# A change to a kernel

A Trainium2 kernel in Tile for eight cores. Each change is traced through the code before it is run; then its result is given, and at the end why.

## The inputs

From the reference program:

~~~python
kernel_name = 'mk_adj_seq_d1_adj_r2_a7f8b7'
~~~

The reference program's inputs, by name, type and shape, before any split over the cores:

~~~text
x: bfloat16 [8, 1024, 256]
adj: bfloat16 [8, 1024, 1024]
L0_gnn_Wq: bfloat16 [256, 256]
L0_gnn_bq: bfloat16 [256]
L0_gnn_Wk: bfloat16 [256, 256]
L0_gnn_bk: bfloat16 [256]
L0_gnn_Wv: bfloat16 [256, 256]
L0_gnn_bv: bfloat16 [256]
L0_gnn_Wo: bfloat16 [256, 256]
L0_gnn_bo: bfloat16 [256]
L0_gnn_gamma: bfloat16 [256]
L0_gnn_beta: bfloat16 [256]
~~~

## The kernel

This version passes the check below.

~~~python
import math
import concourse.bass as bass
from concourse import mybir
from concourse.libnrt import ArmIdentity, PhysicalAddress, get_dma_mask_from_physical
from concourse.masks import make_identity
BF = mybir.dt.bfloat16
F32 = mybir.dt.float32
AF = mybir.ActivationFunctionType
OP = mybir.AluOpType
N, D, H, DK = 1024, 256, 8, 32
NT = N // 128
CH = [(0, 2), (2, 2), (4, 2), (6, 1), (7, 1)]
SCALE = 1.0 / math.sqrt(DK)
SAFE, DOWN = 28.0, 2.0**-54
LOGICAL = [ArmIdentity(k, n=128).logical for k in range(128)]
def input_shard_spec():
    b = ("core_a", "core_b", "hbm")
    return {"x": (b, None, None), "adj": (b, None, None)}
def kernel(tc, ins, outs):
    nc = tc.nc
    x, adj, out = ins["x"][:, :, :], ins["adj"][:, :, :], outs[0][:, :, :]
    W = {k: ins["L0_gnn_W" + k][:, :] for k in "qkvo"}
    B = {k: ins["L0_gnn_b" + k][:] for k in "qkvo"}
    with (
        tc.tile_pool(name="const", bufs=1) as cp,
        tc.tile_pool(name="work", bufs=7) as wp,
        tc.tile_pool(name="small", bufs=4) as sp,
        tc.tile_pool(name="ps_s", bufs=3, space=bass.MemoryType.PSUM) as ps_s,
        tc.tile_pool(name="ps_o", bufs=1, space=bass.MemoryType.PSUM) as ps_o,
        tc.tile_pool(name="ps_m", bufs=1, space=bass.MemoryType.PSUM) as ps_m,
    ):
        ident = cp.tile([128, 128], BF, name="ident")
        make_identity(nc, ident[:])
        xr = x[0].rearrange("(p t) d -> p t d", t=NT)
        ar = adj[0].rearrange("(p t) k -> p t k", t=NT)
        xs = [cp.tile([128, 2, D], BF, name=f"xs{i}") for i in range(4)]
        wn = {k: cp.tile([128, 2, D], BF, name=f"wn_{k}") for k in "qkvo"}
        adjn = cp.tile([128, NT, N], BF, name="adjn")
        bqk = cp.tile([4, 128], BF, name="bqk")
        bv2 = cp.tile([2, 128], BF, name="bv2")
        bo = cp.tile([1, D], BF, name="bo")
        gb = cp.tile([128, 2, D], BF, name="gb")
        def load_x(eng, i):
            eng.dma_start(xs[i][:], xr[:, 2 * i : 2 * i + 2, :])
        def load_w(eng, k):
            eng.dma_start(wn[k][:], W[k].rearrange("(a p) d -> p a d", p=128))
        def load_adj(eng, c):
            t0, nt = CH[c]
            eng.dma_start(adjn[:, t0 : t0 + nt, :], ar[:, t0 : t0 + nt, :])
        load_x(nc.sync, 0)
        nc.scalar.dma_start(wn["k"][:, 0, :], W["k"][0:128, :])
        nc.sync.dma_start(wn["q"][:, 0, :], W["q"][0:128, :])
        nc.sync.dma_start(bqk[0:2, :], B["q"].rearrange("(g p) -> g p", p=128))
        nc.scalar.dma_start(bqk[2:4, :], B["k"].rearrange("(g p) -> g p", p=128))
        load_x(nc.sync, 1)
        load_x(nc.sync, 2)
        load_x(nc.sync, 3)
        load_w(nc.sync, "v")
        load_adj(nc.sync, 0)
        nc.sync.dma_start(wn["k"][:, 1, :], W["k"][128:256, :])
        nc.sync.dma_start(wn["q"][:, 1, :], W["q"][128:256, :])
        load_adj(nc.sync, 1)
        load_w(nc.sync, "o")
        nc.sync.dma_start(bv2[:], B["v"].rearrange("(g p) -> g p", p=128))
        nc.sync.dma_start(bo[:], B["o"].unsqueeze(0))
        nc.sync.dma_start(gb[:, 0, :], ins["L0_gnn_gamma"][:].unsqueeze(0).to_broadcast([128, D]))
        nc.sync.dma_start(gb[:, 1, :], ins["L0_gnn_beta"][:].unsqueeze(0).to_broadcast([128, D]))
        for c in range(2, len(CH)):
            load_adj(nc.sync, c)
        one = cp.tile([128, 128], BF, name="one")
        nc.vector.memset(one[:], 1.0)
        mhalf = cp.tile([128, 2], F32, name="mhalf")
        nc.vector.memset(mhalf[:], -0.5)
        heads = cp.tile([128, 4], BF, name="heads")
        nc.vector.memset(heads[:], 0.0)
        for h in range(4):
            nc.vector.memset(heads[h * DK : (h + 1) * DK, h : h + 1], 1.0)
        heads_f = cp.tile([128, 4], F32, name="heads_f")
        nc.vector.tensor_copy(heads_f[:], heads[:])
        warm = sp.tile([128, 1], F32, name="warm")
        nc.scalar.activation(warm[:], mhalf[:, 0:1], AF.Exp)
        wT = {k: cp.tile([128, 2, D], BF, name=f"wT_{k}") for k in "qkvo"}
        xT = cp.tile([128, 2, N], BF, name="xT")
        qT = cp.tile([128, 2, N], BF, name="qT")
        kT = cp.tile([128, 2, N], BF, name="kT")
        v_sb = cp.tile([128, NT, H, DK + 1], BF, name="v_sb")
        nc.vector.memset(v_sb[:, :, :, DK : DK + 1], 1.0)
        adjT = [cp.tile([128, NT, nt, 128], BF, name=f"adjT{c}") for c, (_, nt) in enumerate(CH)]
        bT = cp.tile([128, 4], F32, name="bT")
        bvT = cp.tile([128, 2], BF, name="bvT")
        brow = cp.tile([128, D], BF, name="brow")
        nc.gpsimd.memset(brow[:], 0.0)
        row0 = cp.tile([128, 128], BF, name="row0")
        nc.gpsimd.memset(row0[:], 0.0)
        nc.gpsimd.memset(row0[0:1, :], 1.0)
        onat = [cp.tile([128, 2, nt, 2, 128], BF, name=f"onat{c}") for c, (_, nt) in enumerate(CH)]
        oT = [cp.tile([128, 2, nt * 128], BF, name=f"oT{c}") for c, (_, nt) in enumerate(CH)]
        sq = cp.tile([128, 2, N], BF, name="sq")
        mx = cp.tile([128, 2], BF, name="mx")
        safe = cp.tile([1, 1], mybir.dt.int32, name="safe")
        ysb = [cp.tile([128, nt, D], BF, name=f"ysb{c}") for c, (_, nt) in enumerate(CH)]
        SETS = [[range(1, 8)] if c < len(CH) - 3 else [range(1, 4), range(4, 8)] for c in range(len(CH))]
        recv = [
            [cp.tile([128, len(rs), nt * D], BF, name=f"recv{c}_{i}") for i, rs in enumerate(SETS[c])]
            for c, (_, nt) in enumerate(CH)
        ]
        outv = out.rearrange("r (p t) d -> p r t d", t=NT)
        ET = mybir.EngineType
        ENGS = [ET.PE, ET.DVE, ET.Activation, ET.Pool, ET.SP]
        S_, V_ = nc.scalar, nc.vector
        LAST = len(CH) - 1
        fins = {}
        def ps(pool, shape, dt):
            if pool == "s":
                return ps_s.tile(shape, dt, name="s_ps", tag="s")
            if pool == "o":
                return ps_o.tile(shape, dt, name="o_ps", tag="o")
            return ps_m.tile(shape, dt, name="m_ps", tag="m")
        def evict(eng, dst, src, bias=None):
            if eng is nc.scalar:
                if bias is None:
                    nc.scalar.copy(dst, src)
                else:
                    nc.scalar.activation(dst, src, AF.Identity, bias=bias)
            elif bias is None:
                nc.vector.tensor_copy(dst, src)
            else:
                nc.vector.tensor_scalar(dst, src, bias, None, op0=OP.add)
        def w_mm(pt, k, gs):
            for a in range(2):
                for n, g in enumerate(gs):
                    nc.tensor.transpose(
                        pt[:, a, n * 128 : (n + 1) * 128], wn[k][:, g, a * 128 : (a + 1) * 128], ident[:]
                    )
        def x_mm(pt, i):
            for a in range(2):
                for j in range(2):
                    nc.tensor.transpose(
                        pt[:, a, j * 128 : (j + 1) * 128], xs[i][:, j, a * 128 : (a + 1) * 128], ident[:]
                    )
        def proj_mm(pp, k, g, i):
            for a in range(2):
                nc.tensor.matmul(
                    pp, wT[k][:, a, g * 128 : (g + 1) * 128], xT[:, a, i * 256 : (i + 1) * 256], start=(a == 0), stop=(a == 1)
                )
        def w_step(k, pool="m"):
            pt = ps(pool, [128, 2, 256], BF)
            w_mm(pt, k, [0, 1])
            return lambda: evict(V_, wT[k][:], pt[:])
        def wkq1_step():
            pt = ps("m", [128, 2, 2, 128], BF)
            w_mm(pt[:, 0], "k", [1])
            w_mm(pt[:, 1], "q", [1])
            def ev():
                evict(V_, wT["k"][:, :, 128:256], pt[:, 0])
                evict(V_, wT["q"][:, :, 128:256], pt[:, 1])
            return ev
        def p_step(k, g, pairs, pool="m", eng=V_):
            pp = ps(pool, [128, len(pairs) * 256], F32)
            for n, i in enumerate(pairs):
                proj_mm(pp[:, n * 256 : (n + 1) * 256], k, g, i)
            dst = (kT if k == "k" else qT)[:, g, pairs[0] * 256 : (pairs[-1] + 1) * 256]
            col = (2 if k == "k" else 0) + g
            return lambda: evict(eng, dst, pp[:], bias=bT[:, col : col + 1])
        def q1_step():
            pp = ps("m", [128, 2, 256], F32)
            for g in range(2):
                proj_mm(pp[:, g, :], "q", g, 1)
            def ev():
                for g in range(2):
                    evict(V_, qT[:, g, 256:512], pp[:, g, :], bias=bT[:, g : g + 1])
            return ev
        def v_step(i, pool="m"):
            pp = ps(pool, [128, 2, D], F32)
            for j in range(2):
                for a in range(2):
                    nc.tensor.matmul(
                        pp[:, j, :], xT[:, a, (2 * i + j) * 128 : (2 * i + j + 1) * 128], wT["v"][:, a, :],
                        start=(a == 0), stop=(a == 1),
                    )
            return lambda: evict(
                V_, v_sb[:, 2 * i : 2 * i + 2, :, 0:DK], pp[:].rearrange("p t (h d) -> p t h d", h=H)
            )
        def bvT_step(pool="m"):
            pt = ps(pool, [128, 2], BF)
            nc.tensor.transpose(pt[:], bv2[:], ident[0:2, 0:2])
            return lambda: nc.vector.tensor_copy(bvT[:], pt[:])
        def brow_step():
            pb = ps("m", [1, D], F32)
            for a in range(2):
                nc.tensor.matmul(pb[:], bvT[:, a : a + 1], wT["o"][:, a, :], start=(a == 0), stop=False)
            nc.tensor.matmul(pb[:], one[0:1, 0:1], bo[:], start=False, stop=True)
            return lambda: evict(V_, brow[0:1, :], pb[:])
        def adj_step(c, hf, pool="m"):
            nt = CH[c][1]
            nj = 8 // nt
            pt = ps(pool, [128, nj, nt, 128], BF)
            t0 = CH[c][0]
            src = adjn[:, t0 : t0 + nt, :].rearrange("p t (k j) -> p t j k", j=NT)
            for j in range(nj):
                for t in range(nt):
                    nc.tensor.transpose(pt[:, j, t, :], src[:, t, hf * nj + j, :], ident[:])
            return lambda: nc.vector.tensor_scalar(
                adjT[c][:, hf * nj : hf * nj + nj, :, :], pt[:], 1e-8, DOWN, op0=OP.max, op1=OP.mult
            )
        def o_step(c, gs, pool="m", eng=V_):
            nt = CH[c][1]
            pt = ps(pool, [128, len(gs), nt, 128], BF)
            for n, g in enumerate(gs):
                for t in range(nt):
                    nc.tensor.transpose(pt[:, n, t, :], onat[c][:, bass.ds(ok[0], 1), t, g, :].squeeze(1), ident[:])
            return lambda: evict(
                eng, oT[c][:, gs[0] : gs[-1] + 1, :], pt[:].rearrange("p g t q -> p g (t q)")
            )
        ok = [None]
        def sq_step(k, g):
            src = qT if k == "q" else kT
            nc.vector.tensor_tensor(sq[:, g, :], src[:, g, :], src[:, g, :], op=OP.mult)
        def norm_step(k):
            pn = ps("m", [128, 2, NT, 4], F32)
            for g in range(2):
                for t in range(NT):
                    nc.tensor.matmul(
                        pn[:, g, t, :], sq[:, g, t * 128 : (t + 1) * 128], heads[:], start=True, stop=True
                    )
            j = "qk".index(k)
            return lambda: nc.vector.tensor_reduce(
                mx[:, j : j + 1], pn[:].rearrange("p g t h -> p (g t h)"), axis=mybir.AxisListType.X, op=OP.max
            )
        def flag_step():
            pf = ps("m", [1, 2, 128], F32)
            for j in range(2):
                nc.tensor.matmul(pf[:, j, :], mx[:, j : j + 1], ident[:], start=True, stop=True)
            def ev():
                m2 = sp.tile([1, 2], F32, name="m2")
                nc.vector.tensor_reduce(m2[:], pf[:], axis=mybir.AxisListType.X, op=OP.max)
                pr = sp.tile([1, 1], F32, name="pr")
                nc.vector.tensor_tensor(pr[:], m2[:, 0:1], m2[:, 1:2], op=OP.mult)
                nc.vector.tensor_scalar(safe[:], pr[:], (SAFE / SCALE) ** 2, None, op0=OP.is_le)
            return ev
        def guarded():
            ok[0] = nc.values_load(safe[0:1, 0:1], engines=ENGS, min_val=0, max_val=1,
                                   skip_runtime_bounds_check_because="is_le gives 0 or 1")
            with tc.If(ok[0] == 0):
                true_max()
        def true_max():
            la = cp.tile([128, N], F32, name="la")
            lg = cp.tile([128, N], F32, name="lg")
            qh = cp.tile([128, 128], BF, name="qh")
            pq = cp.tile([128, NT, 128], BF, name="pq")
            pqT = cp.tile([128, NT, 128], BF, name="pqT")
            st = cp.tile([128, 4], F32, name="sm")
            res = cp.tile([128, NT, D], BF, name="res")
            with tc.For_i(0, NT, 1) as t:
                nc.vector.tensor_scalar(
                    la[:].rearrange("p (j k) -> p j k", j=NT),
                    adjn[:, bass.ds(t, 1), :].squeeze(1).rearrange("p (k j) -> p j k", j=NT),
                    1e-8, None, op0=OP.max,
                )
                nc.scalar.activation(la[:], la[:], AF.Ln)
                with tc.For_i(0, 2, 1) as g, tc.For_i(0, 4, 1) as r:
                    nc.vector.tensor_scalar(
                        qh[:], qT[:, bass.ds(g, 1), bass.ds(t * 128, 128)].squeeze(1), heads_f[:, bass.ds(r, 1)], None,
                        op0=OP.mult,
                    )
                    for hf in range(2):
                        sc = ps("m", [128, 512], F32)
                        nc.tensor.matmul(
                            sc[:], qh[:], kT[:, bass.ds(g, 1), hf * 512 : (hf + 1) * 512].squeeze(1), start=True, stop=True
                        )
                        nc.vector.scalar_tensor_tensor(
                            lg[:, hf * 512 : (hf + 1) * 512], sc[:], SCALE, la[:, hf * 512 : (hf + 1) * 512],
                            op0=OP.mult, op1=OP.add,
                        )
                    nc.vector.tensor_reduce(st[:, 0:1], lg[:], axis=mybir.AxisListType.X, op=OP.max)
                    nc.vector.tensor_scalar(st[:, 1:2], st[:, 0:1], -1.0, None, op0=OP.mult)
                    nc.scalar.activation(
                        pq[:].rearrange("p j k -> p (j k)"), lg[:], AF.Exp, bias=st[:, 1:2], accum_out=st[:, 2:3]
                    )
                    nc.vector.reciprocal(st[:, 3:4], st[:, 2:3])
                    pt = ps("m", [128, NT, 128], BF)
                    for j in range(NT):
                        nc.tensor.transpose(pt[:, j, :], pq[:, j, :], ident[:])
                    nc.vector.tensor_copy(pqT[:], pt[:])
                    po = ps("m", [128, DK], F32)
                    for j in range(NT):
                        nc.tensor.matmul(
                            po[:], pqT[:, j, :], v_sb[:, j, bass.ds(g * 4 + r, 1), 0:DK].squeeze(1),
                            start=(j == 0), stop=(j == NT - 1),
                        )
                    nc.vector.tensor_scalar(
                        res[:, bass.ds(t, 1), bass.ds((g * 4 + r) * DK, DK)].squeeze(1), po[:], st[:, 3:4], None,
                        op0=OP.mult,
                    )
            for c, (t0, nt) in enumerate(CH):
                nc.vector.tensor_copy(
                    onat[c][:, 0].rearrange("p t g d -> p t (g d)"), res[:, t0 : t0 + nt, :]
                )
            nc.scalar.activation(st[:, 0:1], st[:, 1:2], AF.Exp)
        pys = {}
        def y_res(c, pool="m"):
            t0, nt = CH[c]
            py = pys[c] = ps(pool, [128, nt, D], F32)
            for t in range(nt):
                tt = t0 + t
                nc.tensor.matmul(py[:, t, :], ident[:], xs[tt // 2][:, tt % 2, :], start=(t == 0), stop=False,
                                 skip_group_check=True)
                nc.tensor.matmul(py[:, t, :], row0[:], brow[:], start=False, stop=False, skip_group_check=True)
        def y_proj(c, gs):
            nt = CH[c][1]
            for t in range(nt):
                for g in gs:
                    nc.tensor.matmul(
                        pys[c][:, t, :], oT[c][:, g, t * 128 : (t + 1) * 128], wT["o"][:, g, :],
                        start=False, stop=(g == 1), skip_group_check=True,
                    )
        lns, pows = {}, {}
        def ln_a(c):
            nt = CH[c][1]
            st = sp.tile([128, nt, 6], F32, name="st")
            lns[c] = st
            for t in range(nt):
                nc.vector.bn_stats(st[:, t, :], pys[c][:, t, :])
        def ln_b(c):
            nt = CH[c][1]
            py, st = pys[c], lns[c]
            mv = sp.tile([128, nt, 2], F32, name="mv")
            rs = sp.tile([128, nt], F32, name="rs")
            z = sp.tile([128, nt, D], F32, name="z", bufs=2)
            for t in range(nt):
                nc.vector.bn_aggr(mv[:, t, :], st[:, t, :])
            nc.vector.tensor_scalar(rs[:], mv[:, :, 1], 1e-5, None, op0=OP.add)
            pows[c] = lambda: nc.gpsimd.tensor_tensor(rs[:], rs[:], mhalf[:, 0:nt], op=OP.pow)
            for t in range(nt):
                nc.vector.scalar_tensor_tensor(
                    z[:, t, :], py[:, t, :], mv[:, t, 0:1], gb[:, 0, :], op0=OP.subtract, op1=OP.mult
                )
            def fin():
                for t in range(nt):
                    nc.vector.scalar_tensor_tensor(
                        ysb[c][:, t, :], z[:, t, :], rs[:, t : t + 1], gb[:, 1, :], op0=OP.mult, op1=OP.add
                    )
            fins[c] = fin
        def ln_act(c):
            py = pys[c][:, 0, :]
            nm = sp.tile([128, 1], F32, name="nm")
            ss = sp.tile([128, 1], F32, name="ss")
            rs = sp.tile([128, 1], F32, name="rs1")
            z = sp.tile([128, D], F32, name="z1", bufs=1)
            junk = [sp.tile([128, D], F32, name=f"junk{i}", bufs=1) for i in range(2)]
            nc.scalar.activation(junk[0][:], py, AF.Identity, scale=-1.0 / D, accum_out=nm[:])
            nc.scalar.activation(junk[1][:], py, AF.Square, bias=nm[:], accum_out=ss[:])
            nc.gpsimd.tensor_scalar(rs[:], ss[:], 1.0 / D, 1e-5, op0=OP.mult, op1=OP.add)
            nc.gpsimd.tensor_tensor(rs[:], rs[:], mhalf[:, 0:1], op=OP.pow)
            def fin():
                nc.vector.scalar_tensor_tensor(z[:], py, nm[:], gb[:, 0, :], op0=OP.add, op1=OP.mult)
                nc.vector.scalar_tensor_tensor(ysb[c][:, 0, :], z[:], rs[:], gb[:, 1, :], op0=OP.mult, op1=OP.add)
            fins[c] = fin
        with tc.collective(
            replica_groups=[list(range(8))], shared_outs=[r[:] for rc in recv for r in rc], sems=sum(map(len, SETS))
        ) as cc:
            def exchange(c):
                t0, nt = CH[c]
                for arm in tc.SwitchCoreId([mybir.EngineType.Pool, mybir.EngineType.SP], n=128):
                    me = arm.logical % 8
                    base = int(arm) // 8 * 8
                    zero = next(PhysicalAddress.from_phys(k) for k in range(base, base + 8) if LOGICAL[k] % 8 == 0)
                    sem0 = sum(len(rs) for rs in SETS[:c])
                    if me:
                        i = next(i for i, rs in enumerate(SETS[c]) if me in rs)
                        cc.remote_dma(
                            recv[c][i][:, me - SETS[c][i][0], :],
                            ysb[c][:].rearrange("p t d -> p (t d)"),
                            remote_sem=cc.sems[sem0 + i],
                            pid=zero.pnc,
                            routing_id=zero.rid,
                            dma_engine_mask=get_dma_mask_from_physical(arm.pa.phys, zero.phys),
                        )
                    else:
                        if c == 0:
                            cc.wait_entry_barrier(synchronizes=[recv[0][0][:]])
                        nc.sync.dma_start(outv[:, 0, t0 : t0 + nt, :], ysb[c][:])
                        for i, rs in enumerate(SETS[c]):
                            total = sum(
                                bin(get_dma_mask_from_physical(k, zero.phys)).count("1")
                                for k in range(base, base + 8)
                                if LOGICAL[k] % 8 in rs
                            )
                            cc.wait_inc(cc.sems[sem0 + i], total, acquire=[recv[c][i][:]])
                            nc.sync.dma_start(
                                outv[:, rs[0] : rs[-1] + 1, t0 : t0 + nt, :],
                                recv[c][i][:].rearrange("p r (t d) -> p r t d", t=nt),
                            )
            bats = []
            for c, (t0, nt) in enumerate(CH):
                for g in range(2):
                    nb = 2 * nt
                    bats += [(c, g, i, nb) for i in range(nb)]
            n = len(bats)
            sps, pes, pms, ops = {}, {}, {}, {}
            fill = [None]
            def score(b):
                c, g, i, nb = bats[b]
                t0, nt = CH[c]
                nk = NT // nb
                s = [ps("s", [128, 2, nk, nt * 128], F32) for _ in range(2)]
                for k2 in range(nk):
                    kt = i * nk + k2
                    for h in range(4):
                        r = h * DK
                        nc.tensor.matmul(
                            s[h // 2][:, h % 2, k2, :],
                            kT[r : r + DK, g, kt * 128 : (kt + 1) * 128],
                            qT[r : r + DK, g, t0 * 128 : (t0 + nt) * 128],
                            start=True,
                            stop=True,
                        )
                sps[b] = s
            def soft(b):
                pes[b] = wp.tile([128, 4, 512], BF, name="pe")
                s = sps.pop(b)
                for lo, hi in [(0, 2), (2, 4)] if b < n - 1 else [(0, 2), (2, 3), (3, 4)]:
                    pr = lo // 2
                    nc.scalar.activation(
                        pes[b][:, lo:hi, :],
                        s[pr][:, lo - 2 * pr : hi - 2 * pr].rearrange("p h k q -> p h (k q)"),
                        AF.Exp,
                        scale=SCALE,
                    )
            def mask(b, eng, lo, hi):
                c, g, i, nb = bats[b]
                nt = CH[c][1]
                nk = NT // nb
                if b not in pms:
                    pms[b] = wp.tile([128, 4, nk, nt * 128], BF, name="pm", bufs=10)
                eng.tensor_tensor(
                    pms[b][:, lo:hi].rearrange("p h k q -> p h (k q)"),
                    pes[b][:, lo:hi, :],
                    adjT[c][:, i * nk : (i + 1) * nk, :, :]
                    .rearrange("p k t q -> p (k t q)")
                    .unsqueeze(1)
                    .to_broadcast([128, hi - lo, 512]),
                    op=OP.mult,
                )
            def pv(b, pool="o", keep=0):
                c, g, i, nb = bats[b]
                nt = CH[c][1]
                nk = NT // nb
                if i == 0:
                    full = ps(pool, [128, 512], F32)
                    ops[c, g] = full[:, 0 : nt * 4 * (DK + 1)].rearrange("p (t h d) -> p t h d", t=nt, h=4)
                    fill[0] = full
                o, pm = ops[c, g], pms[b]
                def hold():
                    for _ in range(keep):
                        nc.tensor.matmul(
                            fill[0][:, 384:512], ident[:], ident[:], start=False, stop=False, skip_group_check=True
                        )
                if i == nb - 1:
                    hold()
                for h in range(4):
                    for k2 in range(nk):
                        kt = i * nk + k2
                        for t in range(nt):
                            nc.tensor.matmul(
                                o[:, t, h, :],
                                pm[:, h, k2, t * 128 : (t + 1) * 128],
                                v_sb[:, kt, g * 4 + h, :],
                                start=(i == 0 and k2 == 0 and h == 0 and t == 0),
                                stop=(i == nb - 1 and k2 == nk - 1 and h == 3 and t == nt - 1),
                                skip_group_check=True,
                            )
                if i < nb - 1:
                    hold()
            def norm(b):
                c, g, i, nb = bats[b]
                nt = CH[c][1]
                if i == nb - 1:
                    o = ops[c, g]
                    rc = sp.tile([128, nt, 4, 1], F32, name="rc")
                    nc.vector.reciprocal(rc[:], o[:, :, :, DK : DK + 1])
                    nc.vector.tensor_tensor(
                        onat[c][:, 1, :, g, :].rearrange("p t (h d) -> p t h d", h=4),
                        o[:, :, :, 0:DK],
                        rc[:].to_broadcast([128, nt, 4, DK]),
                        op=OP.mult,
                    )
            with tc.manual_schedule(engines={ET.PE, ET.DVE, ET.Activation, ET.Pool}):
                wu = ps("m", [128, 512], F32)
                for _ in range(19):
                    nc.tensor.matmul(wu[:, 0:128], one[:], one[:], start=True, stop=True)
                x0 = ps("s", [128, 2, 256], BF)
                x_mm(x0, 0)
                evict(V_, xT[:, :, 0:256], x0[:])
                wk0 = ps("s", [128, 2, 128], BF)
                w_mm(wk0, "k", [0])
                evict(S_, wT["k"][:, :, 0:128], wk0[:])
                wq0 = ps("s", [128, 2, 128], BF)
                w_mm(wq0, "q", [0])
                evict(V_, wT["q"][:, :, 0:128], wq0[:])
                bp = ps("m", [128, 4], BF)
                nc.tensor.transpose(bp[:], bqk[:], ident[0:4, 0:4])
                nc.vector.tensor_copy(bT[:], bp[:])
                kp = ps("s", [128, 256], F32)
                proj_mm(kp[:], "k", 0, 0)
                qp = ps("s", [128, 256], F32)
                proj_mm(qp[:], "q", 0, 0)
                evict(V_, kT[:, 0, 0:256], kp[:], bias=bT[:, 2:3])
                evict(S_, qT[:, 0, 0:256], qp[:], bias=bT[:, 0:1])
                x1 = ps("o", [128, 2, 256], BF)
                x_mm(x1, 1)
                evict(V_, xT[:, :, 256:512], x1[:])
                score(0)
                p_step("k", 0, [1])()
                x2 = ps("o", [128, 2, 512], BF)
                x_mm(x2[:, :, 0:256], 2)
                x_mm(x2[:, :, 256:512], 3)
                evict(V_, xT[:, :, 512:1024], x2[:])
                A, C, D1, D2, D3, X = {}, {}, {}, {}, {}, {}
                def put(d, w, f):
                    d.setdefault(w, []).append(f)
                def step2(w, f, first=False):
                    put(C, w, lambda: D1.setdefault(w + 1, []).insert(0 if first else len(D1.get(w + 1, [])), f()))
                put(A, 0, lambda: p_step("k", 0, [2, 3], "o"))
                put(C, 0, lambda: adj_step(0, 0))
                put(A, 1, wkq1_step)
                put(C, 1, lambda: adj_step(0, 1, "o"))
                put(A, 2, lambda: p_step("k", 1, [0, 1]))
                put(A, 2, lambda: p_step("q", 1, [0], "o"))
                step2(3, lambda: p_step("k", 1, [2, 3], "o"))
                put(A, 3, lambda: w_step("v"))
                step2(3, lambda: v_step(0))
                step2(4, lambda: v_step(1, "o"))
                step2(5, q1_step)
                step2(5, lambda: v_step(2, "o"))
                step2(6, lambda: adj_step(1, 0))
                step2(6, lambda: v_step(3, "o"))
                step2(7, lambda: adj_step(1, 1))
                step2(4, lambda: w_step("o"))
                step2(7, lambda: bvT_step("o"), first=True)
                step2(8, brow_step)
                put(D2, 8, lambda: sq_step("k", 0))
                step2(9, lambda: p_step("q", 0, [2, 3]))
                put(D2, 9, lambda: sq_step("k", 1))
                step2(10, lambda: p_step("q", 1, [2, 3]))
                step2(11, lambda: norm_step("k"))
                step2(12, lambda: adj_step(2, 0))
                put(D2, 12, lambda: sq_step("q", 0))
                step2(13, lambda: adj_step(2, 1))
                put(D2, 13, lambda: sq_step("q", 1))
                step2(14, lambda: norm_step("q"))
                put(C, 15, flag_step)
                put(A, 16, lambda: adj_step(3, 0))
                GUARD = 17
                put(C, 17, lambda: adj_step(4, 0))
                for c, w in ((0, 18), (1, 22), (2, 26)):
                    put(A, w, lambda c=c: o_step(c, [0, 1]))
                    if c < 1:
                        w += 1
                        put(C, w, lambda c=c: y_res(c))
                    else:
                        put(A, w + 1, lambda c=c: y_res(c))
                    put(C, w + 1, lambda c=c: y_proj(c, [0, 1]))
                    put(D1, w + 2, lambda c=c: ln_a(c))
                    put(D2, w + 2, lambda c=c: ln_b(c))
                    put(X, w + 2, lambda c=c: pows[c]())
                    put(D2 if c == 2 else D3, w + 3 if c < 2 else 30, lambda c=c: fins[c]())
                    if c < 2:
                        put(X, w + 4, lambda c=c: exchange(c))
                put(A, 30, lambda: late(o_step(3, [0, 1])))
                put(C, 31, lambda: y_res(3, "s"))
                put(C, 31, lambda: y_res(4))
                put(X, 30, lambda: exchange(2))
                def late(e):
                    put(D2, 30, e)
                PV, nxt = {}, 0
                for w in range(8, n):
                    k = 2 if w in (8, 11, 14, 15, 21, 25) else 1
                    PV[w] = [b for b in range(nxt, nxt + k) if b <= w - 2]
                    nxt += len(PV[w])
                assert nxt == n - 2
                KEEP = {11: 4, 13: 2, 14: 3, 16: 6, 17: 6, 18: 3, 19: 3, 21: 2, 24: 5, 25: 2, 26: 3, 28: 7, 29: 4, 30: 5}
                p, l = LAST - 1, LAST
                def dmask(b):
                    if b < n - 1:
                        mask(b, nc.vector, 2 if pool2(b) else 1, 4)
                    else:
                        mask(b, nc.vector, 0, 2)
                        mask(b, nc.vector, 2, 3)
                        mask(b, nc.vector, 3, 4)
                def pool2(b):
                    return b < 5 or b == n - 2 or b < n - 3 and (b % 2 == 0 or b > n - 6)
                for w in range(n):
                    soft(w)
                    if w + 1 < n:
                        score(w + 1)
                    if w == GUARD:
                        guarded()
                    evs = [fn() for fn in A.get(w, [])]
                    for fn in D1.get(w, []):
                        fn()
                    for e in evs:
                        if e:
                            e()
                    if w:
                        dmask(w - 1)
                    pvs = PV.get(w, [])
                    for b in pvs[:1]:
                        pv(b, keep=KEEP.get(w, 0))
                        if b < n - 3:
                            norm(b)
                    for fn in D2.get(w, []):
                        fn()
                    for fn in C.get(w, []):
                        e = fn()
                        if e:
                            e()
                    for b in pvs[1:]:
                        pv(b)
                        norm(b)
                    for fn in D3.get(w, []):
                        fn()
                    if w < n - 1:
                        mask(w, nc.gpsimd, 0, 2 if pool2(w) else 1)
                    for fn in X.get(w, []):
                        fn()
                y_proj(p, [0, 1])
                ln_act(p)
                pv(n - 2, "s")
                dmask(n - 1)
                norm(n - 3)
                pv(n - 1)
                o_step(l, [0], "s", S_)()
                norm(n - 1)
                e = o_step(l, [1], "s", S_)
                y_proj(l, [0])
                e()
                fins[p]()
                exchange(p)
                y_proj(l, [1])
                ln_a(l)
                ln_b(l)
                pows[l]()
                fins[l]()
                exchange(l)
~~~

## The check

Each version is built for the chip and then run in the instruction-level simulator with its race detector on. The run must end, and the outputs must be finite and agree with the reference within bounds. A version can fail by a data race, a semaphore race, a deadlock, NaN or inf, wrong values, a read of memory that it has not written, or a refusal by the build. The simulator fills memory that was never written with NaN and refuses most reads of bytes that still belong to an earlier tile. Tile gives a tile its slot at its first write; tiles of one tag take their slots in the order in which the code first writes them, while other ready work may be reordered; a deadlock over slots is found when the kernel is built. The race detector takes semaphore waits and drains, with what follows from them, as order. Queue order serves between TensorE's matmuls and transposes, except in the row-tile case below; on another engine it does not order a compute instruction's write after an earlier compute instruction's read, whatever the distance. It also counts as data races, when nothing orders them, two engines on one PSUM bank and 32-partition quadrant, reads included; two matmuls from different row tiles of one tiling mode into one bank and quadrant; and two Pool instructions in which different Q7 cores both read or both write the same 16 partitions, the cores being counted from each operand's start partition. A wait on an engine's compute instruction covers its earlier compute instructions. Most reads of SBUF or PSUM bytes last written under another tensor's name are refused, padding included.

## Change 1, to the kernel above

~~~diff
--- before.py
+++ after.py
@@ -162,6 +162,16 @@
             dst = (kT if k == "k" else qT)[:, g, pairs[0] * 256 : (pairs[-1] + 1) * 256]
             col = (2 if k == "k" else 0) + g
             return lambda: evict(eng, dst, pp[:], bias=bT[:, col : col + 1])
+        def kq1_step():
+            pk, pq = ps("m", [128, 2, 256], F32), ps("o", [128, 256], F32)
+            proj_mm(pk[:, 0, :], "k", 1, 0)
+            proj_mm(pq[:], "q", 1, 0)
+            proj_mm(pk[:, 1, :], "k", 1, 1)
+            def ev():
+                evict(V_, kT[:, 1, 0:256], pk[:, 0, :], bias=bT[:, 3:4])
+                evict(V_, qT[:, 1, 0:256], pq[:], bias=bT[:, 1:2])
+                evict(V_, kT[:, 1, 256:512], pk[:, 1, :], bias=bT[:, 3:4])
+            return ev
         def q1_step():
             pp = ps("m", [128, 2, 256], F32)
             for g in range(2):
@@ -524,9 +534,8 @@
                 put(A, 0, lambda: p_step("k", 0, [2, 3], "o"))
                 put(C, 0, lambda: adj_step(0, 0))
                 put(A, 1, wkq1_step)
-                put(C, 1, lambda: adj_step(0, 1, "o"))
-                put(A, 2, lambda: p_step("k", 1, [0, 1]))
-                put(A, 2, lambda: p_step("q", 1, [0], "o"))
+                put(A, 1, lambda: adj_step(0, 1, "o"))
+                put(A, 2, kq1_step)
                 step2(3, lambda: p_step("k", 1, [2, 3], "o"))
                 put(A, 3, lambda: w_step("v"))
                 step2(3, lambda: v_step(0))
@@ -536,9 +545,9 @@
                 step2(6, lambda: adj_step(1, 0))
                 step2(6, lambda: v_step(3, "o"))
                 step2(7, lambda: adj_step(1, 1))
-                step2(4, lambda: w_step("o"))
+                step2(8, lambda: w_step("o"))
                 step2(7, lambda: bvT_step("o"), first=True)
-                step2(8, brow_step)
+                put(C, 16, brow_step)
                 put(D2, 8, lambda: sq_step("k", 0))
                 step2(9, lambda: p_step("q", 0, [2, 3]))
                 put(D2, 9, lambda: sq_step("k", 1))
@@ -579,7 +588,7 @@
                     PV[w] = [b for b in range(nxt, nxt + k) if b <= w - 2]
                     nxt += len(PV[w])
                 assert nxt == n - 2
-                KEEP = {11: 4, 13: 2, 14: 3, 16: 6, 17: 6, 18: 3, 19: 3, 21: 2, 24: 5, 25: 2, 26: 3, 28: 7, 29: 4, 30: 5}
+                KEEP = {11: 4, 13: 2, 14: 3, 16: 6, 17: 6, 18: 3, 19: 3, 21: 2, 24: 5, 25: 5, 26: 5, 28: 7, 29: 4, 30: 5}
                 p, l = LAST - 1, LAST
                 def dmask(b):
                     if b < n - 1:
~~~

### Trace

1. The diff by hunk.
 - Hunk 1 adds `kq1_step`: `pk` [128,2,256] F32 on tag "m", `pq` [128,256] F32 on tag "o", and three evictions into `kT[:,1,0:512]` and `qT[:,1,0:256]`.
 - Hunk 2 moves `adj_step(0,1,"o")` from C to A in window 1 and replaces the two `p_step` calls of window 2 with `kq1_step`.
 - Hunk 3 moves `w_step("o")` from `step2(4)` to `step2(8)`, and `brow_step` from `step2(8)` to `put(C, 16)`; both use tag "m".
 - Hunk 4 raises KEEP[25] from 2 to 5 and KEEP[26] from 3 to 5: more filler matmuls into `fill[0][:, 384:512]`.

2. Shapes in `kq1_step`. `pk` is 2·256·4 = 2048 bytes, one bank; `pq` is 1024 bytes, inside one bank. `proj_mm(pk[:, 0, :], "k", 1, 0)` contracts 128 partitions of `wT["k"][:, a, 128:256]` with `xT[:, a, 0:256]`, giving [128,256]. Third call: i=1, `xT[:, a, 256:512]`. Bias columns: `p_step` uses col = 2+g = 3 for k and 0+g = 1 for q; the new lines use `bT[:, 3:4]` and `bT[:, 1:2]`. The destinations 0:256 and 256:512 of `kT[:,1]` together cover what `p_step("k",1,[0,1])` wrote, and `qT[:,1,0:256]` what the q call wrote. Values are unchanged.

3. Does the second `start=True` in the `pk` bank destroy `pk[:, 0, :]`? The first group (a=0 start, a=1 stop) has finished before the third `proj_mm` begins. The Trainium skill's PSUM page says `first_mm` clears the bits, not the data, and only an open group would suffer. No matmul adds to `pk[:, 0, :]` afterwards, so the data stands.

4. Can VectorE read `pk[:, 0, :]` while TensorE writes `pk[:, 1, :]` in the same bank? `ev()` runs only through `evs`, after all of `kq1_step`'s matmuls have been issued, so the first eviction comes after the third projection in program order. Tile serializes same-bank pairs of two engines within a tensor, so that read waits for the last matmul, and no bank collision arises. `pq` sits in another tile and hence another bank.

5. Slots "m" and "o" (one each) over windows 0 to 3.
 - w0: A `p_step("k",0,[2,3],"o")`, evicted by `evs`; C `adj_step(0,0)` on "m", evicted at once through `e()`.
 - w1: A `wkq1_step` takes "m", `adj_step` takes "o"; both are issued on TensorE, then both evicted in `evs`. Neither needs the other's slot, so issuing both first cannot block.
 - w2: `kq1_step` takes "m" and "o", both free since w1; evicted in `evs`.
 - w3: A `w_step("v")` "m", evicted; C `p_step("k",1,[2,3],"o")` and `v_step(0)` "m", evicted in D1 of w4.
 Each tag's previous tile has its last reader earlier in VectorE order than anything needing the slot. No cycle.

6. Producers before consumers here. `score(4)`, the first of g=1, is issued in w3 and needs `kT[:,1,0:256]` and `qT[:,1,0:256]`: evicted in w2. `score(5)` in w4 needs `kT[:,1,256:512]`: w2. `wT["k"]` and `wT["q"]` columns 128:256 come from `wkq1_step` in w1, before `kq1_step`. `xT` 0:512 is written in the prologue.

7. The moved `adj_step(0,1)`: nt=2, nj=4, so it writes `adjT[0][:, 4:8]`. Batch 2 (i=2, nk=2) reads rows 4:6, first in the Pool mask at the end of w2; batches 0 and 1 read 0:4. The eviction in w1 now precedes `dmask(0)` on VectorE, which reads 0:2 only. Its source `adjn[:, 0:2, :]` comes from `load_adj(nc.sync, 0)`, which waits on no compute. Closed.

8. Tag "m" from w4 on. `v_step(0)` is evicted in D1 of w4. w4 now issues only `v_step(1,"o")`. w5: `q1_step`, evicted w6. w6: `adj_step(1,0)`, evicted w7. w7: `adj_step(1,1)`, evicted w8. w8: `w_step("o")` in C, after that eviction, evicted in D1 of w9. w9: `p_step("q",0,[2,3])` in C, after D1. Afterwards w10 to w14 stay as before, with the w14 `norm_step("q")` evicted in D1 of w15.

9. Windows 15 to 18. `flag_step` (C, w15) is evicted immediately. `adj_step(3,0)` (A, w16) is evicted in that window's `evs`, before C. `brow_step` (C, w16) then takes "m" and, since it is put directly, `e()` evicts it at once. In w17 `guarded()` opens the `If`, whose body also takes "m"; the brow eviction is already emitted on VectorE before it, so the slot is free. `adj_step(4,0)` and `o_step(0)` follow.

10. Does late `wT["o"]` or `brow` leave a reader early? Readers of `wT["o"]` are `brow_step` (w16) and `y_proj` (first at w20); the writer is now D1 of w9. Readers of `brow` are `y_res`, first in C of w19; row 0 is written in w16 and the remaining rows by the Pool memset. `bvT` is written in D1 of w8 and persists in the const pool. `true_max` uses neither. `bvT_step("o")` is evicted by `D1[8]` before `pv` takes "o" in w8, as the insert at index 0 keeps it there.

11. KEEP. With 4 batches per group for c<3 and 2 after, n=32. Running `PV`: w8 0,1; w11 4,5; w14 8,9; w15 10,11; w21 17,18; w25 22,23; w26 24. Batch 22 is c=2, g=1, i=2 of nb=4: hold follows the loops. Batch 24 is c=3, g=0, i=0: hold also follows, after the group's `start=True` on a fresh tile.

12. Could fillers touch results or read unwritten PSUM? Results take columns 0:264 (nt=2) or 0:132 (nt=1); fillers use 384:512. The group's first matmul clears the whole bank's bits, so the first filler overwrites and later ones add finite identities. Nothing reads those columns. TensorE keeps its order, `norm` waits as usual, and all operands start at partition 0 with 128 rows.

13. Weighing. No fault is found in order, slots, shapes or values. The riskiest new access is the two-part use of the `pk` bank; it closes because `return ev` defers every read until after the third `proj_mm` and Tile makes that read wait for the last matmul. Next is `brow_step` in w16, closed by the immediate `e()` before `guarded()` and by the first `y_res` in w19. The forecast is a pass.

Verdict before the run: it passes the check (chance of passing: 94 in 100).

### Result

The version passed the check.

## Why change 1 passed

A near version deadlocked:

~~~text
concourse.bass_interp.DeadlockException: Deadlock detected!
Tile m_ps_1076 (needed by I-1029, BassTileConditionalBlock from kernel.py::254) is waiting for a slot of tag 'm' of pool 'ps_m' (bufs=1); all of that tag's slots are held by m_ps_1003.
If the tiles on a line above must be live at the same time, raise bufs= for their tag or give some of them another tag.
Core 0, ins I-1112, InstTensorCopy from kernel.py::126 deadlocked waiting for instruction I-1029, BassTileConditionalBlock from kernel.py::254 to start in instruction I-1112
[cut]
~~~

From that version to this one:

~~~diff
--- before.py
+++ after.py
@@ -548,5 +548,5 @@
                 step2(8, lambda: w_step("o"))
                 step2(7, lambda: bvT_step("o"), first=True)
-                step2(16, brow_step)
+                put(C, 16, brow_step)
                 put(D2, 8, lambda: sq_step("k", 0))
                 step2(9, lambda: p_step("q", 0, [2, 3]))
~~~

The change could most easily have broken where the single "m" slot meets the guard. `ps_m` has `bufs=1`, and `true_max()`, inside `with tc.If(ok[0] == 0):`, takes "m" tiles itself. `guarded()` stands before the D1 loop in window 17 (`GUARD = 17`), and under `tc.manual_schedule` that order holds for the compute engines. Any "m" tile still waiting in `D1[17]` would therefore keep the slot until after the conditional block.

`put(C, 16, brow_step)` prevents that: the C loop runs `e = fn()` and then `e()`, so `evict(V_, brow[0:1, :], pb[:])` is issued in window 16.

The near version wrote `step2(16, brow_step)`, which puts that eviction into `D1[17]`. Its message fits: the conditional block waits for the "m" slot held by `m_ps_1003`, and an `InstTensorCopy` is stuck behind that block. The message does not name the builder of either; but the one line that differs moves only the eviction of `pb`, so the held tile is `pb` and the copy is its eviction. The deciding rule, one slot and a conditional block scheduled as one unit, follows from the code and the message. Tile found the cycle while building, so nothing reached a chip.

The bank shared by both halves of `pk` also holds, because `ev` is called after all three `proj_mm` calls and Tile makes its reads wait for the last matmul.

The trace in hindsight. The forecast was right. Step 9 decided it: `brow_step` is evicted at once, before `guarded()` emits the `If` whose body takes "m". Steps 5 and 8 recount correctly for the other "m" and "o" tiles, and step 11's n=32 and its batches 22 and 24 also recount. No step's conclusion is false, but step 10 gives a loose reason: any place in `D1[8]`, not only index 0, runs before that window's `pv`. The pass settles the open doubts, for the build and the simulator, about the shared `pk` bank, the later `w_step("o")` and the extra fillers. No step rested on left-out lines.

To carry over. When a deferred eviction is moved next to a conditional block in a manual schedule, check that every single-slot tag from which the block's body takes a new tile has been read out in code order before the block.
